# A change to a kernel

A Trainium2 kernel in raw Bass. Each change is traced through the code before it is run; then its result is given, and at the end why.

## The inputs

From the reference program:

~~~python
kernel_name = 'mk_vit_tower_d2_tok_img256_r4_e4b103'
~~~

The reference program's inputs, by name, type and shape:

~~~text
x: float32 [4, 3, 224, 224]
L0_tok_ln1_g: float32 [192]
L0_tok_ln1_b: float32 [192]
L0_tok_W1: float32 [192, 64]
L0_tok_b1: float32 [64]
L0_tok_ln2_g: float32 [64]
L0_tok_ln2_b: float32 [64]
L0_tok_Wp1: float32 [64, 64]
L0_tok_bp1: float32 [64]
L0_tok_lnp_g: float32 [64]
L0_tok_lnp_b: float32 [64]
L0_tok_Wp2: float32 [64, 64]
L0_tok_bp2: float32 [64]
L0_attn_wq: float32 [64, 64]
L0_attn_wk: float32 [64, 64]
L0_attn_wv: float32 [64, 64]
L0_attn_wa: float32 [64, 128]
L0_attn_wg: float32 [64, 64]
L0_attn_wo: float32 [64, 64]
L0_attn_gn_weight: float32 [64]
L0_attn_gn_bias: float32 [64]
L0_attn_bias: float32 [64]
L0_ffn_sW1: float32 [64, 64]
L0_ffn_sb1: float32 [64]
L0_ffn_sW2: float32 [64, 128]
L0_ffn_sb2: float32 [128]
L0_ffn_sW3: float32 [128, 64]
L0_ffn_sb3: float32 [64]
L0_ffn_eW1: float32 [4, 64, 128]
L0_ffn_eb1: float32 [4, 128]
L0_ffn_eW2: float32 [4, 128, 64]
L0_ffn_eb2: float32 [4, 64]
L0_ffn_eW3: float32 [4, 64, 64]
L0_ffn_eb3: float32 [4, 64]
L0_ffn_gW: float32 [64, 4]
L0_ffn_gb: float32 [4]
L1_attn_Q: float32 [8, 32, 64]
L1_attn_K: float32 [8, 32, 64]
L1_attn_VO: float32 [8, 64, 64]
L1_ffn_router_w: float32 [8, 64]
L1_ffn_w1: float32 [8, 64, 64]
L1_ffn_b1: float32 [8, 64]
L1_ffn_w2: float32 [8, 64, 64]
L1_ffn_b2: float32 [8, 64]
~~~

## The kernel

This version passes the check below. Parts that the changes do not touch are left out, as marked.

~~~python
from contextlib import ExitStack
import numpy as np
import concourse.bass as bass
from concourse import mybir
from concourse.alu_op_type import AluOpType as ALU
F32 = mybir.dt.float32
F32R = mybir.dt.float32r
ACT = mybir.ActivationFunctionType
AX = mybir.AxisListType
B, C, IMG, PS = 4, 3, 224, 8
NP = IMG // PS
TOK = NP * NP
HALF = TOK // 2
HCOL = NP // 2
D = 64
FEAT = C * PS * PS
KF = FEAT // 2
REP = 3
# ... lines 19 to 21 left out
REST = HALF % T
OROWS = D + REST
HEADS, R = 8, 32
# ... lines 25 to 35 left out
OJ, OC = 2, HCOL // 2
GROUPS = 7
class Tally:
    def __init__(self, start=0):
        self.n, self.reg = start, 0
    def one(self):
        self.n += 1
        return 1
# ... lines 44 to 48 left out
    before = {t: t.n for t in per}
# ... lines 50 to 57 left out
TABLE_A = [("ident", 128), ("w1_t", FEAT), ("c64", D), ("ln1_g", 2), ("ln1_b", 2), ("b1", 1),
           ("wp1_t", 128), ("wp2_t", 128), ("wo_t", 128), ("wp2", 128),
           ("wg", 128), ("wo", 128), ("sw1", 128), ("ew1", E0 * 128), ("ew2", E0 * D),
           ("ew3", E0 // 2 * D), ("sw2", 2 * 128), ("sw3", D), ("gw", R), ("eb3", 128),
           ("sel0", E0 * 128), ("gb", 2 * E0), ("idx0", E0),
           ("qk", 2 * 2 * 2 * 128), ("vo", HEADS * D), ("fold", D), ("e63", 1),
           ("ln2_g", 1), ("ln2_b", 1), ("bp1", 1),
           ("lnp_g", 1), ("lnp_b", 1), ("bp2", 1), ("gn_w", 1), ("gn_b", 1), ("abias", 1),
           ("sb1", 1), ("eb1", E0), ("sb2", 1), ("eb2", E0 // 2), ("sb3", 1)]
TABLE_B = [("ident", 128), ("center", 128), ("mean", 128), ("router", R), ("mw1", PAIRS * 128),
           ("mw2", PAIRS * D), ("mb2", 128), ("sel1", E1 * 128), ("idx1", E1), ("mb1", PAIRS)]
def columns(table):
    at, out = 0, {}
    for name, n in table:
        out[name] = (at, at + n)
        at += n
    return out, at
COLS_A, WIDTH_A = columns(TABLE_A)
EARLY_A = COLS_A["wp1_t"][0]
COLS_B, WIDTH_B = columns(TABLE_B)
def build(nc, x, table_a, table_b, out):
    ctx = ExitStack()
    with ctx:
        def sem(name):
            return ctx.enter_context(nc.semaphore(name))
        def sb(stack, name, shape, dt=F32):
            return stack.enter_context(nc.sbuf_tensor(name, shape, dt))
        wb = sb(ctx, "wb", [128, WIDTH_B])
        H = sb(ctx, "H", [128, B, HALF])
        xhat = sb(ctx, "xhat", [128, B, HALF])
        eps = sb(ctx, "eps", [128, 1])
        means = sb(ctx, "means", [128, R])
        spread = sb(ctx, "spread", [128, 128])
        VB = sb(ctx, "VB", [128, HEADS, 2 * D + 2])
# ... lines 92 to 94 left out
        mhl = sb(ctx, "mhl", [T, 2 * NT], F32R)
        mT = sb(ctx, "mT", [2 * NT, T], F32R)
        reg1 = ExitStack()
        state = sb(reg1, "state", [128, B, HALF])
        act = sb(reg1, "act", [128, B, HALF])
        sel0r = sb(reg1, "sel0r", [96, E0 // 2, 2, 128], F32R)
        eb3r = sb(reg1, "eb3r", [96, 2, 128], F32R)
# ... lines 102 to 107 stand in the diff
        biasc = sb(reg1, "biasc", [128, 3])
        ycol = sb(reg1, "ycol", [128, 1])
        patches = ExitStack()
        X = sb(patches, "X", [T, C, PS, IMG])
        xn = sb(patches, "xn", [T, 2, 4, FEAT])
        xT = sb(patches, "xT", [KF, 2, 2, 4 * T])
# ... lines 114 to 118 left out
        h1 = sb(reg1, "h1", [128, E0, 2, HALF])
        h2 = sb(reg1, "h2", [128, E0 // 2, 2, HALF])
        s1 = sb(reg1, "s1", [128, HALF])
        s2 = sb(reg1, "s2", [128, 2, HALF])
        gate0 = Gate(lambda n, shape, dt=F32: sb(reg1, n, shape, dt), E0)
        wT0 = sb(reg1, "wT0", [96, HALF], F32R)
        reg1.close()
        reg1 = ExitStack()
        QKH = sb(reg1, "QKH", [128, 2, B * 2, TOK], F32R)
        QKL = sb(reg1, "QKL", [128, 2, B * 2, TOK], F32R)
# ... lines 129 to 146 left out
        reg1.close()
        reg1 = ExitStack()
        sqm = sb(reg1, "sqm", [128, B, HALF])
        rsm = sb(reg1, "rsm", [128, HALF])
        wT1 = sb(reg1, "wT1", [96, B, HALF], F32R)
        mb2r = sb(reg1, "mb2r", [96, 2, 128], F32R)
        sel1r = sb(reg1, "sel1r", [96, PAIRS, 2, 128], F32R)
        gate1 = Gate(lambda n, shape, dt=F32: sb(reg1, n, shape, dt), E1)
        HX = sb(reg1, "HX", [128, B, HALF])
        g1 = sb(reg1, "g1", [128, B, PAIRS, 2, HALF])
        Y = sb(reg1, "Y", [128, B, HALF])
        OT = sb(reg1, "OT", [OJ * NP, B, 2, OC * D])
        reg1.close()
        P = ctx.enter_context(nc.psum_tensor("P", [128, 8, 512], F32))
        def bank(n, w=HALF):
            return P[:, n, 0:w]
        def A(name, rows=128):
            lo, hi = COLS_A[name]
            return wa[0:rows, lo:hi]
        def Bt(name, rows=128):
            lo, hi = COLS_B[name]
            return wb[0:rows, lo:hi]
        def col(name, n=0, rows=128):
            lo = COLS_A[name][0] + n
            return wa[0:rows, lo:lo + 1]
        def square_buf(S):
            return sqm if S == 5 else sq
        def rstd_buf(S):
            return rsm if S == 5 else rs
        TOK2, POOL3, GATE, MOE0, ATT, MOE1 = range(6)
        pixels_in, wa_in, wb_in = sem("pixels_in"), sem("wa_in"), sem("wb_in")
        xf_in = [sem(f"xf_in{b}") for b in range(B)]
        vec_step, act_step = sem("vec_step"), sem("act_step")
        pair_full, pair_done, turned_full, turned_done = sem("pair_full"), sem("pair_done"), sem("turned_full"), sem("turned_done")
        gate_full, gate_used, base_ready = sem("gate_full"), sem("gate_used"), sem("base_ready")
        out_full, out_done = sem("out_full"), sem("out_done")
        w1_full, w1_ready, wp1_full, wp1_ready = sem("w1_full"), sem("w1_ready"), sem("wp1_full"), sem("wp1_ready")
        eps_set, woy_ready, sel0_ready, sel1_ready = sem("eps_set"), sem("woy_ready"), sem("sel0_ready"), sem("sel1_ready")
# ... lines 185 to 190 stand in the diff
        main_full, silu_ready, h0_ready = sem("main_full"), sem("silu_ready"), sem("h0_ready")
        h_ready = sem("h_ready")
        rows_cleared = sem("rows_cleared")
        logits_out, logits_turned = sem("logits_out"), sem("logits_turned")
        logits_full, expo_in, expo_out, gates_ready = (sem("logits_full"), sem("expo_in"), sem("expo_out"),
                                                       sem("gates_ready"))
        hid_full, hid_done = sem("hid_full"), sem("hid_done")
        wbc_full, wbc_done, moe_full = sem("wbc_full"), sem("wbc_done"), sem("moe_full")
        qk_full, qk_hi, qk_lo = sem("qk_full"), sem("qk_hi"), sem("qk_lo")
        qk_raw, pool_hi, qk_split = sem("qk_raw"), sem("pool_hi"), sem("qk_split")
        xv_full, xv_done, ones_set = sem("xv_full"), sem("xv_done"), sem("ones_set")
        slot_in = [sem(f"slot_in{s}") for s in range(4)]
        value_in = [sem(f"value_in{s}") for s in range(4)]
        mrow_in = [sem(f"mrow_in{s}") for s in range(4)]
        max_full, max_done, mhl_ready = sem("max_full"), sem("max_done"), sem("mhl_ready")
        turn_full, turn_done = sem("turn_full"), sem("turn_done")
        st_full, exp_done, av_done, ctx_done = sem("st_full"), sem("exp_done"), sem("av_done"), sem("ctx_done")
        proj_full, proj_done = sem("proj_full"), sem("proj_done")
        added, summed, join_full = sem("added"), sem("summed"), sem("join_full")
        stored = [sem(f"stored{b}") for b in range(B)]
# ... lines 211 to 252 left out
        def half_in_loop(s, u, c):
            return HEAD_HALVES * s + 2 * u + c
        def last_in_bank(j):
            return 2 if j < 2 else RING
        def wait_centred(engine, S, b):
            if S == TOK2:
# ... lines 259 to 268 stand in the diff
            return {TOK2: 3, MOE0: 0}.get(S, 4)
        def rstd_bank(S, b):
            return bank(4 + b if S == TOK2 else b) if S != MOE0 else rows_bank(S, b)
        def main_bank(S, b):
            return bank((4 if S == GATE else 0) + (b + 1) % B)
        LN, EXP, SILU = "natural_log", "exp_and_others", "silu_and_others"
        rows = out.rearrange("b (k i h j cd) d -> b i k h j (cd d)", k=REP, i=NP, h=2, j=OJ)
        def store(queue, b, j):
            queue.wait_ge(out_done, 2 * b + 2)
            for k in range(REP):
                queue.dma_start(rows[b, :, k, :, j, :], OT[j * NP:(j + 1) * NP, b, :, :]).then_inc(stored[b], 16)
        @block.sync
        def _(sync):
# ... lines 282 to 285 left out
            sync.dma_start(wa[:, EARLY_A:WIDTH_A], table_a[:, EARLY_A:WIDTH_A]).then_inc(wb_in, 16)
            sync.dma_start(wb[:, :], table_b).then_inc(wb_in, 16)
            def features_in(b):
                sync.wait_ge(normed, 4 * ATT + b + 1)
                for h in range(2):
                    sync.dma_start(XF[:, b, h * HALF:(h + 1) * HALF],
                                   xhat[h * D:(h + 1) * D, b, :]).then_inc(xf_in[b], 16)
            def fill_stacks(i, s):
                rows = slice(s * R, (s + 1) * R)
                for dst, src in ((Qs[0:R, s, :], QKH[rows, 0, i, :]), (Qs[R:2 * R, s, :], QKH[rows, 0, i, :]),
                                 (Qs[2 * R:3 * R, s, :], QKL[rows, 0, i, :]),
                                 (Ks[0:R, s, :], QKH[rows, 1, i, :]), (Ks[R:2 * R, s, :], QKL[rows, 1, i, :]),
                                 (Ks[2 * R:3 * R, s, :], QKH[rows, 1, i, :])):
                    sync.dma_start(dst.bitcast(F32), src.bitcast(F32)).then_inc(slot_in[s], 16)
            def fill_values(b, group, s):
                sync.dma_start(XVs[:, s, :], XV[:, b, :, :].rearrange("p t d -> p (t d)")).then_inc(value_in[s], 16)
                sync.dma_start(VBs[:, s, :], VB[:, group * 4 + s, :]).then_inc(value_in[s], 16)
# ... lines 303 to 307 left out
            sync.wait_ge(qk_lo, 4)
            fill_stacks(0, 0)
            features_in(1)
            fill_stacks(0, 1)
            features_in(2)
            features_in(3)
# ... lines 314 to 319 stand in the diff
                fill_values(0, 0, s)
            rows_to_stack(0, 1)
            def heads(i, b, group):
                for s in range(4):
                    sync.wait_ge(st_full, HEAD_HALVES * (4 * i + s + 1))
                    fill_stacks(i + 1, s)
# ... lines 326 to 342 left out
        def _(scalar):
            scalar.dma_start(wa[:, 0:EARLY_A], table_a[:, 0:EARLY_A]).then_inc(wa_in, 16)
            steps = Tally()
# ... lines 346 to 348 left out
            def turned_patches(g, p):
                scalar.wait_ge(turned, g + 1)
                for k in range(2):
                    nc.scalar.activation(xT[:, p, k, :], P[0:KF, 2 * p + k, 0:4 * T], ACT.Identity,
                                         bias=col("ln1_b", k, KF), scale=col("ln1_g", k, KF)).then_inc(xT_ready, 1)
            def tokens_out(g, p):
                scalar.wait_ge(patch_full, g + 1)
                nc.scalar.activation(
                    state.rearrange("p b (j i) -> p b j i", i=NP)[:, :, bass.ds(2 * g, 2), :].rearrange("p b j i -> p j b i"),
                    P[:, 4 + p, 0:2 * T].rearrange("p (j i b) -> p j b i", j=2, b=B), ACT.Identity,
                    bias=b1c[:, :]).then_inc(t0_done, 1)
            nc.scalar.preload_act_table_set("sqrt_and_others")
# ... lines 361 to 367 left out
                deviations(g + 1, 1 - p)
                turned_patches(g, p)
                tokens_out(g - 1, 1 - p)
            def two(i):
                cycle(2 * i + 1, 1)
                cycle(2 * i + 2, 0)
# ... lines 374 to 386 stand in the diff
                nc.scalar.preload_act_table_set(EXP)
                scalar.wait_ge(act_step, steps.now())
                nc.scalar.activation(rstd_buf(S)[:, :], rstd_buf(S)[:, :], ACT.Exp, scale=-0.5).then_inc(rstd_ready, 1)
            norm(TOK2)
            norm(POOL3)
            nc.scalar.preload_act_table_set(SILU)
            for b in range(B):
                scalar.wait_ge(normed, 4 * POOL3 + b + 1)
                nc.scalar.activation(act[:, b, :], xhat[:, b, :], ACT.Silu, bias=col("lnp_b"), scale=col("lnp_g"))\
                  .then_inc(silu_ready, 1)
            norm(GATE)
            nc.scalar.preload_act_table_set(SILU)
            for b in range(B):
                scalar.wait_ge(main_full, 2 * B + b + 1)
                nc.scalar.activation(state[:, b, :], bank(b), ACT.Silu).then_inc(silu_ready, 1)
            norm(MOE0)
            def exponents(n):
                scalar.wait_ge(expo_in, n + 1)
                if n == 0:
                    nc.scalar.activation(gate0.ex, gate0.dif, ACT.Exp).then_inc(expo_out, 1)
                elif n == 1:
                    nc.scalar.activation(gate0.e21, gate0.d21, ACT.Exp).then_inc(expo_out, 1)
                else:
                    nc.scalar.activation(gate0.e21, gate0.d21, ACT.Tanh, scale=-0.5).then_inc(expo_out, 1)
            def hidden(key, dst, func, bias=None, rows=128, width=HALF):
                k = HID[key]
                scalar.wait_ge(hid_full, k + 1)
                nc.scalar.activation(dst, P[0:rows, k % 4, 0:width], func, **({} if bias is None else dict(bias=bias)))\
                  .then_inc(hid_done, 1)
            for b in range(B + 1):
                c = b - 1
                if b >= 1:
                    if c >= 1:
                        scalar.wait_ge(moe_full, c)
                    for p in range(E0 // 2):
                        for h in range(2):
                            hidden(("l2", c, p, h), h2[:, p, h, :], ACT.Relu, col("eb2", p))
                            if (c, p, h) == (0, 0, 1):
                                exponents(2)
                    for h in range(2):
                        hidden(("s2", c, h), s2[:, h, :], ACT.Relu, col("sb2"))
                if b < B:
                    hidden(("s1", b), s1[:, :], ACT.Relu, col("sb1"))
                for e in range(E0):
                    if e == ROWS_AT and b >= 1:
                        hidden(("wT", c), wT0[:, :], ACT.Copy, rows=96)
                    if b < B:
                        for h in range(2):
                            hidden(("l1", b, e, h), h1[:, e, h, :], ACT.Relu, col("eb1", e))
# ... lines 436 to 444 left out
            def project_raw(b, n):
                q, g = QK_ORDER[n]
                m = 4 * (b - 1) + n
                for h in range(2):
                    scalar.wait_ge(qk_full, 8 * b + 2 * n + h + 1)
                    nc.scalar.activation(QKL[:, q, 2 * b + g, h * HALF:(h + 1) * HALF].bitcast(F32),
                                         bank(LATER_RING[m % 2][h]), ACT.Copy).then_inc(qk_raw, 1)
# ... lines 452 to 461 left out
            def max_rows(i, s, place):
                n, at = place
                scalar.wait_ge(turn_full, 4 * i + s + 1)
                nc.scalar.activation(mT[:, :], P[0:2 * NT, n, at:at + T], ACT.Copy).then_inc(turn_done, 1)
            for j in range(LEAD):
                if j == 8:
                    max_rows(0, 0, FIRST_ROWS)
                if j in BETWEEN:
                    kind, *at = BETWEEN[j]
                    if kind == "qk":
                        project_raw(*at)
                    else:
                        values_out(*at)
# ... lines 475 to 479 left out
            def context_out(n, first):
# ... lines 481 to 483 left out
                nc.scalar.activation(CT[:, :], bank(6), ACT.Copy).then_inc(ctx_done, 1)
# ... lines 485 to 496 left out
            norm(MOE1)
            nc.scalar.preload_act_table_set("gelu_and_others")
            def gelu(m):
                scalar.wait_ge(pair_full, m + 1)
                n = hidden_pair(m)
                nc.scalar.activation(g1[:, m // PAIRS, m % PAIRS, :, :], P[:, n:n + 2, 0:HALF], ACT.Gelu,
                                     bias=Bt("mb1")[:, m % PAIRS:m % PAIRS + 1]).then_inc(pair_done, 1)
# ... lines 504 to 511 left out
                scalar.wait_ge(out_full, 2 * b + part + 1)
                nc.scalar.activation(OT[:, b, :, :].rearrange("p h (c d) -> p h c d", d=D)[:, :, c0:c1, :],
                                     P[0:OJ * NP, part, 0:(c1 - c0) * 128].rearrange("p (c h d) -> p h c d", h=2, d=D),
                                     ACT.Copy).then_inc(out_done, 1)
            for b in range(B):
                for part in range(2):
                    rows_out_of(b, part)
# ... lines 519 to 524 stand in the diff
                        k = 8 * (b - 1) + 2 * n + h
                        cols = (slice(None), q, 2 * b + g, slice(h * HALF, (h + 1) * HALF))
                        pool.wait_ge(qk_raw, k + 1)
                        nc.gpsimd.tensor_copy(QKH[cols], QKL[cols].bitcast(F32)).then_inc(pool_hi, 1)
                        pool.wait_ge(pool_hi, k + 1)
                        nc.gpsimd.tensor_tensor(QKL[cols], QKL[cols].bitcast(F32), QKH[cols].bitcast(F32), ALU.subtract)\
                          .then_inc(qk_split, 1)
            def add_head(b, h):
                pool.wait_ge(proj_done, HEADS * b + h + 1)
                if h == 0:
                    nc.gpsimd.tensor_copy(OUT[:, b, :], part[:, 0, :]).then_inc(added, 1)
                else:
                    pool.wait_ge(added, HEADS * b + h)
                    nc.gpsimd.tensor_tensor(OUT[:, b, :], OUT[:, b, :], part[:, h % HG % 3, :], ALU.add).then_inc(added, 1)
            for n in range(NH - 1):
                add_head(n // HEADS, n % HEADS)
            pool.wait_ge(join_full, 1)
            nc.gpsimd.memset(gate1.wsp[:, :, :].bitcast(F32), 0.0).then_inc(rows_cleared, 1)
            for b in range(B):
                pool.wait_ge(normed, 4 * MOE1 + b + 1)
                nc.gpsimd.tensor_tensor(HX[:, b, :], H[:, b, :], xhat[:, b, :], ALU.add).then_inc(base_ready, 1)
        @block.tensor
        def _(pe):
            def mm(dst, lhsT, rhs, start=True, stop=True, **more):
                return nc.tensor.matmul(dst, lhsT, rhs, start=start, stop=stop, **more)
            pe.wait_ge(wa_in, 16)
            w1_t = A("w1_t", D)
            for k in range(2):
                mm(P[0:KF, 7, k * D:(k + 1) * D], w1_t[:, k * KF:(k + 1) * KF], A("c64", D))
            for h in range(2):
                last = mm(P[h * D:(h + 1) * D, 7, FEAT:FEAT + 1], A("c64", D), A("b1", D))
            last.then_inc(w1_full, 1)
            def turn(g, p):
                pe.wait_ge(xn_ready, g + 1)
                for q in range(4):
                    for k in range(2):
                        last = nc.tensor.transpose(P[0:KF, 2 * p + k, q * T:(q + 1) * T], xn[:, p, q, k * KF:(k + 1) * KF],
                                                   A("ident", T)[:, 0:T])
# ... lines 563 to 575 left out
                turn(2 * i + 2, 0)
                project(2 * i + 1, 1)
            repeat(pe, 0, 3, {}, two)
            project(6, 0)
            def norm(S, source=None, count=None, meanwhile=None):
                if source is not None:
                    for b in range(B):
# ... lines 583 to 589 stand in the diff
                    for b in range(B):
                        meanwhile(b)
                pe.wait_ge(rstd_ready, S + 1)
                for b in range(B):
                    if S != TOK2:
                        pe.wait_ge(copied, B * (S - POOL3) + b + 1)
# ... lines 596 to 619 stand in the diff
            def token_rows(b):
                if b == B - 1:
                    pe.wait_ge(act_step, GATE + 1)
                mm(main_bank(GATE, b), A("wp2"), act[:, b, :]).then_inc(main_full, 1)
# ... lines 624 to 636 stand in the diff
                mm(main_bank(MOE0, b), woy[:, :], state[:, b, :]).then_inc(main_full, 1)
            norm(MOE0, meanwhile=gated_rows)
            def logits(weights, S):
                for b in range(B):
                    pe.wait_ge(normed, 4 * S + b + 1)
                    last = mm(P[b * R:(b + 1) * R, 4, 0:HALF], weights, xhat[:, b, :])
                last.then_inc(logits_full, 1)
            def turn_logits(gate, n):
                pe.wait_ge(logits_out, n)
                for ct in range(NGT):
                    last = nc.tensor.transpose(P[0:GT, 4, ct * 128:(ct + 1) * 128], gate.lt[:, ct * GT:(ct + 1) * GT], Bt("ident"))
                last.then_inc(logits_turned, 1)
            def bank_of(key, first):
# ... lines 650 to 653 left out
                elif k < size:
                    pe.wait_ge(h_ready, B)
                return n
            def gate_rows(n, wsp, b, full):
                for ct in range(NGT):
                    last = nc.tensor.transpose(P[0:96, n, ct * GT:(ct + 1) * GT], wsp[:, ct * B + b, :].bitcast(F32),
                                               Bt("ident", GT)[:, 0:GT])
                last.then_inc(full, 1)
            ew2 = A("ew2").rearrange("p (e n) -> p e n", e=E0)
            ew3 = A("ew3").rearrange("p (e n) -> p e n", e=E0 // 2)
            sw2 = A("sw2").rearrange("p (h n) -> p h n", h=2)
            ew1 = A("ew1").rearrange("p (e n) -> p e n", e=E0)
            def shared_first(b):
                mm(bank(bank_of(("s1", b), 0)), A("sw1"), xhat[:, b, :]).then_inc(hid_full, 1)
            def first_layer(b, amid=None):
                for e in range(E0):
                    if e == ROWS_AT and amid is not None:
                        amid()
                    for h in range(2):
                        n, rows = bank_of(("l1", b, e, h), 0), slice(h * D, (h + 1) * D)
                        mm(bank(n), ew1[rows, e, :], xhat[rows, b, :]).then_inc(hid_full, 1)
# ... lines 675 to 681 left out
            def rows_of(b):
                if b == 0:
                    pe.wait_ge(gates_ready, 1)
                gate_rows(bank_of(("wT", b), 0), gate0.wsp, b, hid_full)
            def broadcast_gate(sel, rows, n):
                if n >= 2:
                    pe.wait_ge(wbc_done, n - 1)
                mm(bank(WBC_BANKS[n % 2]), sel, rows).then_inc(wbc_full, 1)
            logits(A("gw"), MOE0)
            shared_first(0)
            turn_logits(gate0, 1)
            first_layer(0)
            second_layer(0, 0)
            for b in range(B):
                second_layer(b, 1)
                pe.wait_ge(hid_done, HID["s1", b] + 1)
                for h in range(2):
                    rows = slice(h * D, (h + 1) * D)
                    mm(bank(bank_of(("s2", b, h), 0)), sw2[rows, h, :], s1[rows, :]).then_inc(hid_full, 1)
                if b + 1 < B:
                    shared_first(b + 1)
                    first_layer(b + 1, lambda: rows_of(b))
                else:
# ... lines 705 to 711 stand in the diff
                    pe.wait_ge(h_ready, B + b)
                for part in range(2):
                    mm(bank(7), eb3r[:, part, :], wT0[:, :], part == 0, False, skip_group_check=True)
                for h in range(2):
                    mm(P[h * D:(h + 1) * D, 7, 0:HALF], A("sw3"), s2[:, h, :], False, False, skip_group_check=True)
                for m in range(2, E0):
# ... lines 718 to 726 left out
            norm(ATT, h_ready, lambda b: B + b + 1)
            qk = A("qk").rearrange("p (q g h n) -> p q g h n", q=2, g=2, h=2)
            def project_pair(b, n):
                q, g = QK_ORDER[n]
                m = 4 * (b - 1) + n
                for h in range(2):
# ... lines 733 to 742 left out
                    rows = slice(h * D, (h + 1) * D)
                    mm(bank(banks[h]), qk[rows, q, g, h, :], xhat[rows, b, :]).then_inc(qk_full, 1)
            def turn_values(b):
# ... lines 746 to 752 left out
                for t in range(NT):
                    last = nc.tensor.transpose(P[0:T, XV_BANK, t * D:(t + 1) * D], XF[:, b, t * T:(t + 1) * T],
                                               Bt("ident", D)[:, 0:D])
                last.then_inc(xv_full, 1)
            pe.wait_ge(normed, 4 * ATT + 1)
            for n in range(4):
                project_pair(0, n)
            pe.wait_ge(normed, 4 * ATT + B)
# ... lines 761 to 774 left out
            def max_turn(i, s, place):
                n, at = place
                pe.wait_ge(mhl_ready, 4 * i + s + 1)
                nc.tensor.transpose(P[0:2 * NT, n, at:at + T], mhl[:, :].bitcast(F32), Bt("ident", T)[:, 0:T]).then_inc(turn_full, 1)
# ... lines 779 to 850 left out
            for b in range(B):
                if b < B - 1:
                    pe.wait_ge(added, HEADS * (b + 1))
# ... lines 854 to 859 left out
                for h in range(2):
                    own = slice(h * D, h * D + REST)
# ... lines 862 to 866 left out
            def hidden_layer(m):
                if m >= 2:
                    pe.wait_ge(pair_done, m - 1 if m <= 3 * PAIRS else m)
                for h in range(2):
                    rows = slice(h * D, (h + 1) * D)
# ... lines 872 to 935 left out
        def _(vector):
            steps = Tally()
            def own():
                vector.wait_ge(vec_step, steps.now())
            nc.vector.memset(eps[:, :], EPS).then_inc(eps_set, 1)
            nc.vector.memset(VB[:, :, :], 0.0).then_inc(vec_step, steps.one())
            nc.vector.memset(means[:, :], 0.0).then_inc(vec_step, steps.one())
# ... lines 943 to 946 left out
            def stats(g, p):
                for q in range(4):
                    nc.vector.bn_stats(bst[:, p, q, :], pixels(g, q)).then_inc(vec_step, steps.one())
# ... lines 950 to 953 left out
            def apply(g, p):
                vector.wait_ge(sd_ready, g + 1)
                nc.vector.reciprocal(ri[:, p, :], sd[:, p, :]).then_inc(vec_step, steps.one())
                own()
                for q in range(4):
                    last = nc.vector.tensor_scalar(xn[:, p, q, :].rearrange("p (r w) -> p r w", w=PS), pixels(g, q),
                                                   mv[:, p, q, 0:1], ri[:, p, q:q + 1], ALU.subtract, ALU.mult)
# ... lines 961 to 966 left out
            own()
# ... lines 968 to 977 left out
                cycle(2 * i + 2, 0)
            repeat(vector, 0, 2, {steps: 10}, two)
            cycle(5, 1)
            apply(6, 0)
            def split_weights(hi, lo, w):
                nc.vector.tensor_copy(hi, w).then_inc(vec_step, steps.one())
# ... lines 984 to 996 stand in the diff
                for b in range(B):
# ... lines 998 to 1037 stand in the diff
                    nc.vector.tensor_scalar(H[:, b, :], main_bank(GATE, b), col("bp2"), None, ALU.add).then_inc(h0_ready, 1)
            def gate_out():
                vector.wait_ge(h0_ready, B)
                for b in range(B):
                    vector.wait_ge(main_full, 3 * B + b + 1)
                    nc.vector.scalar_tensor_tensor(H[:, b, :], main_bank(MOE0, b), col("abias"), H[:, b, :], ALU.add, ALU.add)\
                      .then_inc(h_ready, 1)
            norm(GATE, tokenizer_out)
            norm(MOE0, gate_out)
            def tt(o, a, b_, op):
                nc.vector.tensor_tensor(o, a, b_, op).then_inc(vec_step, steps.one())
                own()
            def reduce(o, a, op):
                nc.vector.tensor_reduce(o, a, AX.X, op).then_inc(vec_step, steps.one())
                own()
            def copy_logits(gate, n):
                vector.wait_ge(logits_full, n)
                nc.vector.tensor_copy(gate.lt[:, :], bank(4)).then_inc(logits_out, 1)
            def gating():
                N, E = B * NGT * 2, E0
                gate, idx = gate0, A("idx0", GT).unsqueeze(1).broadcast_to([GT, N, E])
# ... lines 1059 to 1062 left out
                tt(gate.a.rearrange("p (n h) e -> p n (h e)", h=2), lg, A("gb", GT).unsqueeze(1).broadcast_to([GT, N // 2, 2 * E]), ALU.add)
# ... lines 1064 to 1066 left out
                nc.vector.scalar_tensor_tensor(gate.s1[:, :, :], gate.dif, 0.0, idx, ALU.is_equal, ALU.mult)                  .then_inc(vec_step, steps.one())
                own()
                reduce(gate.m[:, :], gate.s1[:, :, :], ALU.max)
                tt(gate.s1[:, :, :], gate.s1[:, :, :], over(gate.m), ALU.is_equal)
                nc.vector.scalar_tensor_tensor(gate.p[:, :, :], gate.s1[:, :, :], -1e30, gate.dif, ALU.mult, ALU.add)                  .then_inc(vec_step, steps.one())
                own()
# ... lines 1073 to 1076 left out
                reduce(gate.v1[:, :], gate.ex, ALU.add)
                nc.vector.reciprocal(gate.v1[:, :], gate.v1[:, :]).then_inc(vec_step, steps.one())
                own()
                vector.wait_ge(expo_out, 2)
                nc.vector.scalar_tensor_tensor(gate.d21, gate.e21, -1.0, gate.v1[:, :], ALU.add, ALU.mult).then_inc(expo_in, 1)
                tt(gate.s2[:, :, :], gate.s2[:, :, :], idx, ALU.mult)
                reduce(gate.m[:, :], gate.s2[:, :, :], ALU.max)
                tt(gate.s2[:, :, :], gate.s2[:, :, :], over(gate.m), ALU.is_equal)
                vector.wait_ge(expo_out, 3)
                nc.vector.tensor_scalar(gate.v1[:, :], gate.e21, 0.5, 0.5, ALU.mult, ALU.add).then_inc(vec_step, steps.one())
                nc.vector.tensor_scalar(gate.v2[:, :], gate.e21, -0.5, 0.5, ALU.mult, ALU.add).then_inc(vec_step, steps.one())
                own()
                tt(gate.s1[:, :, :], gate.s1[:, :, :], over(gate.v1), ALU.mult)
# ... lines 1090 to 1095 stand in the diff
                nc.vector.tensor_tensor(lo, w, hi.bitcast(F32), ALU.subtract).then_inc(gates_ready, 1)
            copy_logits(gate0, 1)
            gating()
            def times_gate(n, buf):
                vector.wait_ge(wbc_full, n + 1)
                nc.vector.tensor_tensor(buf, bank(WBC_BANKS[n % 2]), buf, ALU.mult).then_inc(wbc_done, 1)
            for b in range(B):
# ... lines 1103 to 1105 left out
                nc.vector.scalar_tensor_tensor(H[:, b, :], bank(7), col("sb3"), H[:, b, :], ALU.add, ALU.add)\
                  .then_inc(h_ready, 1)
            norm(ATT)
            for n, (q, g) in enumerate(QK_ORDER):
                for h in range(2):
                    cols = (slice(None), q, g, slice(h * HALF, (h + 1) * HALF))
                    vector.wait_ge(qk_hi, 2 * n + h + 1)
                    nc.vector.tensor_tensor(QKL[cols], bank(FIRST_RING[n % 2][h]), QKH[cols].bitcast(F32), ALU.subtract)\
                      .then_inc(qk_lo, 1)
            def row_max(i, s, t, c, n):
                vector.wait_ge(max_full, HEAD_HALVES * (4 * i + s) + 2 * t + c + 1)
                nc.vector.tensor_reduce(mx[:, s % 2, c, t:t + 1], bank(n)[0:T, :], AX.X, ALU.max)\
                  .then_inc(max_done, 1)
            def minus_max(i, s, turns):
                vector.wait_ge(max_done, 14 * (4 * i + s) + 14)
                nc.vector.tensor_tensor(mxf[:, :], mx[:, s % 2, 0, :], mx[:, s % 2, 1, :], ALU.max).then_inc(vec_step, steps.one())
                own()
                if not (isinstance(turns, int) and turns == 0):
                    vector.wait_ge(turn_full, turns)
                nc.vector.tensor_scalar(mhl[:, 0:NT], mxf[:, :], -1.0, None, ALU.mult).then_inc(vec_step, steps.one())
                own()
                nc.vector.scalar_tensor_tensor(mhl[:, NT:2 * NT], mxf[:, :], -1.0, mhl[:, 0:NT].bitcast(F32),
                                               ALU.mult, ALU.subtract).then_inc(mhl_ready, 1)
            def divide(i, s, first=False):
                got = P[0:OROWS, OUT_BANK, 0:NT * (D + 1)].rearrange("p (t d) -> p t d", d=D + 1)
                vector.wait_ge(proj_full, 4 * i + s + 1)
                nc.vector.reciprocal(zi[:, :], got[:, :, D]).then_inc(vec_step, steps.one())
                own()
                if s == 3:
                    vector.wait_ge(added, 4 * i + 1)
                elif s == 0 and not first:
                    vector.wait_ge(added, 4 * i)
                nc.vector.tensor_tensor(part[:, s % 3, :].rearrange("p (t d) -> p t d", d=D), got[:, :, 0:D],
                                        zi[:, :].unsqueeze(2).broadcast_to([OROWS, NT, D]), ALU.mult).then_inc(proj_done, 1)
# ... lines 1140 to 1161 left out
            nc.vector.tensor_tensor(OUT[:, B - 1, :], OUT[:, B - 1, :], part[:, 0, :], ALU.add).then_inc(summed, 1)
            for b in range(B):
                vector.wait_ge(join_full, b + 1)
                nc.vector.tensor_tensor(H[:, b, :], bank(2 + b), H[:, b, :], ALU.add).then_inc(h_ready, 1)
            def operands():
                nc.vector.tensor_copy(sel1r[:, :, :, :], Bt("sel1", 96).rearrange("p (e h n) -> p e h n", e=PAIRS, h=2))\
                  .then_inc(sel1_ready, 1)
                split_weights(mb2r[:, 0, :], mb2r[:, 1, :], Bt("mb2", 96)).then_inc(sel1_ready, 1)
            norm(MOE1, operands)
            copy_logits(gate1, 2)
            def route():
# ... lines 1173 to 1178 left out
                nc.vector.tensor_copy(gate.p.rearrange("p (n h) e -> p n (h e)", h=2), lg).then_inc(vec_step, steps.one())
# ... lines 1180 to 1182 left out
                nc.vector.scalar_tensor_tensor(gate.s1[:, :, :], gate.p[:, :, :], 0.0, idx, ALU.is_equal, ALU.mult)\
                  .then_inc(vec_step, steps.one())
# ... lines 1185 to 1187 left out
                nc.vector.scalar_tensor_tensor(gate.p[:, :, :], gate.s1[:, :, :], -1e30, gate.p[:, :, :], ALU.mult, ALU.add)\
                  .then_inc(vec_step, steps.one())
# ... lines 1190 to 1197 left out
                nc.vector.tensor_scalar(gate.v1[:, :], gate.e21, 0.5, 0.5, ALU.mult, ALU.add).then_inc(vec_step, steps.one())
                nc.vector.tensor_scalar(gate.v2[:, :], gate.e21, -0.5, 0.5, ALU.mult, ALU.add).then_inc(vec_step, steps.one())
# ... lines 1200 to 1206 left out
                nc.vector.tensor_copy(hi, w).then_inc(vec_step, steps.one())
# ... lines 1208 to 1213 left out
            def block_sum(b):
# ... lines 1215 to 1217 left out
                nc.vector.tensor_tensor(Y[:, b, :].rearrange("p (c j i) -> p c j i", c=OC, j=OJ),
                                        bank(MOE1_BANKS[b % 2]).rearrange(order, c=OC, j=OJ),
                                        HX[:, b, :].rearrange(order, c=OC, j=OJ), ALU.add).then_inc(h_ready, 1)
            for m in range(B * PAIRS):
# ... lines 1222 to 1224 left out
                nc.vector.tensor_tensor(g1[:, b, p, :, :], P[:, n:n + 2, 0:HALF], g1[:, b, p, :, :], ALU.mult).then_inc(gate_used, 1)
# ... lines 1226 to 1238 left out
        self.wsp = tile(f"gate{E}_wsp", [GT, B * NGT, 96], F32R)
def kernel(**inputs):
# ... lines 1241 to 1287 left out
    fold = np.eye(D, dtype=np.float32)
# ... lines 1289 to 1312 left out
    table_b = table(COLS_B, WIDTH_B, common | {
        "router": padded(diag(moe1["router_w"].T)), "mw1": stacked(moe1["w1"].transpose(1, 0, 2)),
        "mw2": moe1["w2"].reshape(PAIRS, 128, D).transpose(1, 0, 2), "mb2": gate_biases(moe1["b2"]),
        "sel1": pair_selectors(E1), "idx1": np.tile(np.arange(E1, 0, -1, dtype=np.float32), (128, 1)),
# ... lines 1317 to 1324 left out
~~~

## The check

Each version is built for the chip and then run in the instruction-level simulator with its race detector on. The run must end, and the outputs must be finite and agree with the reference within bounds. A version can fail by a data race, a semaphore race, a deadlock, NaN or inf, wrong values, a read of memory that it has not written, or a refusal by the build. The simulator fills memory that was never written with NaN and refuses most reads of bytes that still belong to an earlier tile.

## Change 1, to the kernel above

~~~diff
--- before.py
+++ after.py
@@ -102,6 +102,7 @@
         woy = sb(reg1, "woy", [128, 128])
         w1c = sb(reg1, "w1c", [KF, 2, D])
         wp1c = sb(reg1, "wp1c", [128, 128])
+        wp1g = sb(reg1, "wp1g", [128, 128])
         wp2c = sb(reg1, "wp2c", [128, 128])
         woyc = sb(reg1, "woyc", [128, 128])
         b1c = sb(reg1, "b1c", [128, 1])
@@ -185,6 +186,7 @@
         stats_ready, sd_ready, xn_ready = sem("stats_ready"), sem("sd_ready"), sem("xn_ready")
         turned, xT_ready, patch_full, t0_done = sem("turned"), sem("xT_ready"), sem("patch_full"), sem("t0_done")
         vo_full, vb_ready = sem("vo_full"), sem("vb_ready")
+        bias_in, bias_full, rows0_cleared = sem("bias_in"), sem("bias_full"), sem("rows0_cleared")
         means_set, copied, rstd_full = sem("means_set"), sem("copied"), sem("rstd_full")
         centred, squared, var_full, rstd_ready, normed = (sem("centred"), sem("squared"), sem("var_full"),
                                                           sem("rstd_ready"), sem("normed"))
@@ -259,10 +261,14 @@
                 engine.wait_ge(t0_done, GROUPS)
             elif S == POOL3:
                 engine.wait_ge(main_full, b + 1)
+            elif S == MOE0:
+                engine.wait_ge(copied, B * (S - POOL3) + b + 1)
             else:
                 engine.wait_ge(centred, 4 * (S - GATE) + b + 1)
         def bias_of(S):
-            return biasc[:, S - POOL3:S - POOL3 + 1] if S in (POOL3, GATE, MOE0) else None
+            return biasc[:, S - POOL3:S - POOL3 + 1] if S in (POOL3, GATE) else None
+        def squared_by_vector(S):
+            return range(B // 2, B) if S == TOK2 else range(0)
         def rows_bank(S, b):
             return bank(4 + b if S == MOE0 else b)
         def var_bank(S):
@@ -314,6 +320,7 @@
             for s in range(2, 4):
                 fill_stacks(0, s)
             sync.wait_ge(xv_done, 1)
+            sync.wait_ge(vb_ready, 1)
             fill_values(0, 0, 0)
             rows_to_stack(0, 0)
             for s in range(1, 4):
@@ -374,13 +381,18 @@
             repeat(scalar, 0, 2, {}, two)
             cycle(5, 1)
             turned_patches(6, 0)
+            nc.scalar.preload_act_table_set(LN)
             tokens_out(5, 1)
             tokens_out(6, 0)
             def norm(S):
-                nc.scalar.preload_act_table_set(LN)
+                if S != TOK2:
+                    nc.scalar.preload_act_table_set(LN)
                 for b in range(B):
+                    if b in squared_by_vector(S):
+                        continue
                     wait_centred(scalar, S, b)
-                    nc.scalar.activation(square_buf(S)[:, b, :], state[:, b, :] if S == TOK2 else rows_bank(S, b), ACT.Square,
+                    rows = state[:, b, :] if S == TOK2 else xhat[:, b, :] if S == MOE0 else rows_bank(S, b)
+                    nc.scalar.activation(square_buf(S)[:, b, :], rows, ACT.Square,
                                          **({} if bias_of(S) is None else dict(bias=bias_of(S)))).then_inc(squared, 1)
                 scalar.wait_ge(var_full, S + 1)
                 nc.scalar.activation(rstd_buf(S)[:, :], bank(var_bank(S)), ACT.Ln, bias=eps[:, :]).then_inc(act_step, steps.one())
@@ -519,6 +531,8 @@
             store(scalar, B - 1, 1)
         @block.gpsimd
         def _(pool):
+            pool.wait_ge(t0_done, GROUPS)
+            nc.gpsimd.memset(gate0.wsp[:, :, :].bitcast(F32), 0.0).then_inc(rows0_cleared, 1)
             for b in range(1, B):
                 for n, (q, g) in enumerate(QK_ORDER):
                     for h in range(2):
@@ -583,7 +597,7 @@
                         pe.wait_ge(source, count(b))
                         mm(bank(b), Bt("center"), H[:, b, :]).then_inc(centred, 1)
                 for b in range(B):
-                    pe.wait_ge(squared, B * S + b + 1)
+                    pe.wait_ge(squared, B * S + (b + 1 if not len(squared_by_vector(S)) else B))
                     last = mm(P[b * R:(b + 1) * R, var_bank(S), 0:HALF], means[:, :], square_buf(S)[:, b, :])
                 last.then_inc(var_full, 1)
                 if meanwhile is not None:
@@ -596,24 +610,31 @@
                     rows = slice(b * R, (b + 1) * R)
                     mm(rstd_bank(S, b), spread[rows, :], rstd_buf(S)[rows, :]).then_inc(rstd_full, 1)
             pe.wait_ge(wb_in, 32)
-            for h in range(2):
-                last = mm(P[h * D:(h + 1) * D, 0, 0:HEADS * D], A("fold", D), A("vo", D))
-            last.then_inc(vo_full, 1)
-            mm(P[:, 1, 0:128], A("wp1_t"), Bt("center"))
-            mm(P[:, 2, 0:128], A("wp2_t"), Bt("center"))
-            mm(P[:, 2, 128:256], A("wo_t"), Bt("center"))
-            for n, name in enumerate(("bp1", "bp2", "abias")):
-                last = mm(P[:, 1, 128 + n:129 + n], Bt("center"), col(name))
-            last.then_inc(wp1_full, 1)
+            def weights(b):
+                if b == 0:
+                    mm(P[:, 1, 0:128], A("wp1_t"), Bt("center"))
+                    for n, name in enumerate(("bp1", "bp2", "abias")):
+                        last = mm(P[:, 1, 128 + n:129 + n], Bt("center"), col(name))
+                    last.then_inc(wp1_full, 1)
+                elif b == 1:
+                    mm(P[:, 2, 0:128], A("wp2_t"), Bt("center"))
+                    mm(P[:, 2, 128:256], A("wo_t"), Bt("center")).then_inc(wp1_full, 1)
+                elif b == 2:
+                    pe.wait_ge(bias_in, 1)
+                    mm(P[:, 7, 0:1], wp1c[:, :], col("ln2_b")).then_inc(bias_full, 1)
+            def folded(b):
+                if b == 0:
+                    for h in range(2):
+                        last = mm(P[h * D:(h + 1) * D, 5, 0:HEADS * D], A("fold", D), A("vo", D))
+                    last.then_inc(vo_full, 1)
             pe.wait_ge(means_set, 1)
-            norm(TOK2)
-            pe.wait_ge(vb_ready, 1)
+            norm(TOK2, meanwhile=weights)
             pe.wait_ge(wp1_ready, 1)
+            for b in range(B):
+                pe.wait_ge(normed, 4 * TOK2 + b + 1)
+                mm(bank(b), wp1g[:, :], xhat[:, b, :]).then_inc(main_full, 1)
             pe.wait_ge(woy_ready, 1)
-            for b in range(B):
-                pe.wait_ge(normed, 4 * TOK2 + b + 1)
-                mm(bank(b), wp1c[:, :], xhat[:, b, :]).then_inc(main_full, 1)
-            norm(POOL3)
+            norm(POOL3, meanwhile=folded)
             for b in range(B):
                 pe.wait_ge(silu_ready, b + 1)
                 mm(bank(b), wp2c[:, :], act[:, b, :]).then_inc(centred, 1)
@@ -624,13 +645,11 @@
             norm(GATE, meanwhile=token_rows)
             for b in range(B):
                 pe.wait_ge(normed, 4 * GATE + b + 1)
-                mm(bank(b), A("wg"), xhat[:, b, :]).then_inc(main_full, 1)
+                mm(bank(b), A("wg"), act[:, b, :]).then_inc(main_full, 1)
             pe.wait_ge(h0_ready, B)
             for b in range(B):
-                mm(bank(4 + b), Bt("center"), H[:, b, :], True, False)
-            for b in range(B):
                 pe.wait_ge(silu_ready, B + b + 1)
-                mm(bank(4 + b), woyc[:, :], state[:, b, :], False, True).then_inc(centred, 1)
+                mm(bank(4 + b), woyc[:, :], state[:, b, :]).then_inc(centred, 1)
             def gated_rows(b):
                 if b == B - 1:
                     pe.wait_ge(act_step, MOE0 + 1)
@@ -705,7 +724,7 @@
                     rows_of(b)
                 pe.wait_ge(hid_done, HID["wT", b] + 1)
                 if b == 0:
-                    pe.wait_ge(sel0_ready, 1)
+                    pe.wait_ge(sel0_ready, 2)
                 for m in range(2):
                     broadcast_gate(sel0r[:, 0, m, :], wT0[:, :], E0 * b + m)
                 if b >= 1:
@@ -984,13 +1003,21 @@
                 own()
                 return nc.vector.tensor_tensor(lo, w, hi.bitcast(F32), ALU.subtract)
             def norm(S, between=None):
+                for b in squared_by_vector(S):
+                    wait_centred(vector, S, b)
+                    nc.vector.tensor_tensor(square_buf(S)[:, b, :], state[:, b, :], state[:, b, :], ALU.mult).then_inc(squared, 1)
                 if S != TOK2:
                     for b in range(B):
-                        vector.wait_ge(squared, B * S + b + 1)
-                        if bias_of(S) is not None:
-                            ins = nc.vector.tensor_scalar(xhat[:, b, :], rows_bank(S, b), bias_of(S), None, ALU.add)
+                        if S == MOE0:
+                            vector.wait_ge(centred, 4 * (S - GATE) + b + 1)
+                            ins = nc.vector.scalar_tensor_tensor(xhat[:, b, :], rows_bank(S, b), biasc[:, 2:3], xhat[:, b, :],
+                                                                 ALU.add, ALU.add)
                         else:
-                            ins = nc.vector.tensor_copy(xhat[:, b, :], rows_bank(S, b))
+                            vector.wait_ge(squared, B * S + b + 1)
+                            if bias_of(S) is not None:
+                                ins = nc.vector.tensor_scalar(xhat[:, b, :], rows_bank(S, b), bias_of(S), None, ALU.add)
+                            else:
+                                ins = nc.vector.tensor_copy(xhat[:, b, :], rows_bank(S, b))
                         ins.then_inc(copied, 1)
                 if between is not None:
                     between()
@@ -998,40 +1025,40 @@
                     if S != TOK2:
                         vector.wait_ge(copied, B * (S - POOL3) + b + 1)
                     vector.wait_ge(rstd_full, B * S + b + 1)
-                    ins = nc.vector.tensor_tensor(xhat[:, b, :], (state if S == TOK2 else xhat)[:, b, :], rstd_bank(S, b), ALU.mult)
-                    if S == TOK2:
-                        ins.then_inc(vec_step, steps.one())
-                        own()
-                        ins = nc.vector.tensor_scalar(xhat[:, b, :], xhat[:, b, :], col("ln2_g"), col("ln2_b"), ALU.mult, ALU.add)
-                    ins.then_inc(normed, 1)
-            def first_operands():
-                vector.wait_ge(wb_in, 32)
-                own()
-                nc.vector.tensor_copy(means[:, 0:2], Bt("mean")[:, 0:128:D]).then_inc(vec_step, steps.one())
-                for h in range(2):
-                    last = nc.vector.tensor_copy(spread[h * D:(h + 1) * D, :], Bt("sel1", D)[:, 0:128])
-                last.then_inc(means_set, 1)
+                    nc.vector.tensor_tensor((act if S == GATE else xhat)[:, b, :], (state if S == TOK2 else xhat)[:, b, :],
+                                            rstd_bank(S, b), ALU.mult).then_inc(normed, 1)
+            def weights():
+                vector.wait_ge(wp1_full, 1)
+                nc.vector.tensor_copy(wp1c[:, :], P[:, 1, 0:128]).then_inc(bias_in, 1)
+                nc.vector.tensor_scalar(wp1g[:, :], P[:, 1, 0:128], col("ln2_g"), None, ALU.mult)
+                vector.wait_ge(wp1_full, 2)
+                nc.vector.tensor_copy(wp2c[:, :], P[:, 2, 0:128])
+                nc.vector.tensor_copy(biasc[:, :], P[:, 1, 128:131]).then_inc(vec_step, steps.one())
+                vector.wait_ge(bias_full, 1)
+                nc.vector.tensor_scalar(ycol[:, :], col("gn_w"), 0.0, col("gn_b"), ALU.mult, ALU.add).then_inc(vec_step, steps.one())
+                own()
+                nc.vector.tensor_tensor(biasc[:, 0:1], biasc[:, 0:1], P[:, 7, 0:1], ALU.add).then_inc(wp1_ready, 1)
+                nc.vector.tensor_scalar(woy[:, :], A("wo"), ycol[:, :], None, ALU.mult)
+                nc.vector.tensor_scalar(woyc[:, :], P[:, 2, 128:256], ycol[:, :], None, ALU.mult).then_inc(woy_ready, 1)
+            def later_operands():
                 vector.wait_ge(vo_full, 1)
                 for h in range(2):
                     part_ = slice(h * D, (h + 1) * D)
                     at = h * (D + 1)
-                    nc.vector.tensor_copy(VB[part_, :, at:at + D], P[part_, 0, 0:HEADS * D].rearrange("p (e d) -> p e d", d=D))
+                    nc.vector.tensor_copy(VB[part_, :, at:at + D], P[part_, 5, 0:HEADS * D].rearrange("p (e d) -> p e d", d=D))
                     last = nc.vector.tensor_copy(VB[part_, :, at + D], wa[part_, COLS_A["e63"][0]:COLS_A["e63"][1]].broadcast_to([D, HEADS]))
                 last.then_inc(vb_ready, 1)
-                vector.wait_ge(wp1_full, 1)
-                nc.vector.tensor_copy(wp1c[:, :], P[:, 1, 0:128])
-                nc.vector.tensor_copy(wp2c[:, :], P[:, 2, 0:128])
-                nc.vector.tensor_copy(biasc[:, :], P[:, 1, 128:131]).then_inc(wp1_ready, 1)
-                nc.vector.tensor_scalar(ycol[:, :], col("gn_w"), 0.0, col("gn_b"), ALU.mult, ALU.add).then_inc(vec_step, steps.one())
-                own()
-                nc.vector.tensor_scalar(woy[:, :], A("wo"), ycol[:, :], None, ALU.mult)
-                nc.vector.tensor_scalar(woyc[:, :], P[:, 2, 128:256], ycol[:, :], None, ALU.mult).then_inc(woy_ready, 1)
                 nc.vector.tensor_copy(sel0r[:, :, :, :], A("sel0", 96).rearrange("p (e h n) -> p e h n", e=E0 // 2, h=2))\
                   .then_inc(sel0_ready, 1)
-                nc.vector.memset(gate0.wsp[:, :, :].bitcast(F32), 0.0).then_inc(vec_step, steps.one())
-                split_weights(eb3r[:, 0, :], eb3r[:, 1, :], A("eb3", 96))
-            norm(TOK2, first_operands)
-            norm(POOL3)
+                split_weights(eb3r[:, 0, :], eb3r[:, 1, :], A("eb3", 96)).then_inc(sel0_ready, 1)
+            vector.wait_ge(wb_in, 32)
+            own()
+            nc.vector.tensor_copy(means[:, 0:2], Bt("mean")[:, 0:128:D]).then_inc(vec_step, steps.one())
+            for h in range(2):
+                last = nc.vector.tensor_copy(spread[h * D:(h + 1) * D, :], Bt("sel1", D)[:, 0:128])
+            last.then_inc(means_set, 1)
+            norm(TOK2, weights)
+            norm(POOL3, later_operands)
             def tokenizer_out():
                 for b in range(B):
                     vector.wait_ge(main_full, B + b + 1)
@@ -1090,6 +1117,7 @@
                 tt(gate.s2[:, :, :], gate.s2[:, :, :], over(gate.v2), ALU.mult)
                 tt(gate.p[:, :, :], gate.s1[:, :, :], gate.s2[:, :, :], ALU.add)
                 w = gate.p.rearrange("p (n h) e -> p n (h e)", h=2)
+                vector.wait_ge(rows0_cleared, 1)
                 hi, lo = gate.wsp[:, :, 0:2 * E], gate.wsp[:, :, 32:32 + 2 * E]
                 nc.vector.tensor_copy(hi, w).then_inc(vec_step, steps.one())
                 own()
~~~

### Trace

1. The hunks in order.
 - SBUF gains `wp1g` [128,128], and semaphores `bias_in`, `bias_full`, `rows0_cleared` appear.
 - `wait_centred` for MOE0 now waits `copied`; `bias_of` drops MOE0; `squared_by_vector(TOK2)` is range(2,4).
 - Sync waits `vb_ready` before `fill_values`.
 - Scalar moves the LN preload ahead of the last two `tokens_out`, skips b=2,3 in TOK2, and squares `xhat` in MOE0.
 - GpSimd clears `gate0.wsp` after `t0_done`.
 - PE waits `squared` 4 in TOK2. Weight folding moves into `weights` (banks 1, 2, 7) and `folded` (bank 5). `wp1g` replaces `wp1c`, `wg` reads `act`, and the `center`@H term goes.
 - `sel0_ready` is awaited at 2.
 - Vector squares TOK2 b=2,3, adds into `xhat` in MOE0, writes GATE's normed result to `act`, and splits its operands into `weights` and `later_operands`. It waits `rows0_cleared` before writing `wsp`.

2. `squared` now has two incrementers. In TOK2 scalar gives 2 and vector gives 2; can a PE wait pass on the wrong ones? The wait is `B * S + (b + 1 if not len(...) else B)` = 4 for every b, so all four are needed. POOL3 waits 5..8, and the fifth increment, one of scalar's, needs `main_full` 1, which PE gives only after TOK2's `normed`. No foreign increment can fill 1..4.

3. Vector's squares read `state` after `t0_done` 7, scalar's last write. Where `sq` lies is in left-out lines; if it shares bytes with the patches, `t0_done` 7 follows project(6), hence all turns and all `xT` reads, and through the turns' `xn_ready` waits vector's own `apply` reads. The same chain covers the GpSimd memset of `gate0.wsp`. Vector waits `rows0_cleared` 1 before the first `hi` write, and PE's `gates_ready` comes after that, so the cleared columns are ordered too.

4. Start of vector: `wb_in` 32 then `own()` covers the `means` memset; `means_set` follows the `means` and `spread` copies. PE waits `wb_in` and `means_set`, neither depending on PE's later work. No cycle.

5. The `weights` handshake, as a possible deadlock. PE: var matmuls (bank 3), weights(0) → `wp1_full` 1, weights(1) → 2, weights(2) waits `bias_in` 1. Vector: waits `wp1_full` 1, copies `wp1c` → `bias_in`, scales `wp1g`, waits 2, copies `wp2c` and `biasc`, waits `bias_full`. Each wait is met by an instruction already reached on the other side. Then PE waits `rstd_ready`, given by scalar after `var_full`. It closes.

6. Bank collisions in step 5. The Trainium skill's PSUM page says two engines on one bank and quadrant collide even on disjoint columns. Bank 1 is written by weights(0) only, before `wp1_full` 1. Bank 2 is written by weights(1) before count 2, while vector reads bank 1. Bank 7 is read after `bias_full`. The earlier contents of banks 0–3 were read by scalar's `turned_patches`, which precede `t0_done`. Next writers: `mm(bank(b), wp1g...)` waits `normed` b+1, and vector's `normed` comes after the `woyc` read of bank 2 on its FIFO queue. Bank 3 was read by Ln before `rstd_ready`.

7. Values of the folding. Formerly xhat = g·n + β and the row was wp1cᵀxhat. Now `wp1g` scales each partition (the input dimension of lhsT) by `ln2_g`, and P[:,7,0:1] = wp1cᵀ·`ln2_b` goes into `biasc[:,0:1]`. Both `biasc`'s copy and `ycol` raise `vec_step`, and `own()` sits before the in-place add, so the read-after-write hazard of the VectorE page is covered. One PSUM input only: legal. `biasc` column 0 reaches scalar through `wp1_ready` → PE → `main_full`.

8. `folded` writes bank 5 in POOL3. Before it, bank 5 was `rstd_bank(TOK2,1)`, read before `normed` 2, which PE awaited. POOL3 uses banks 0–3 for rows and 4 for variance. Vector reads bank 5 in `later_operands`, before POOL3's `normed`; token_rows(0) in GATE writes bank(4+1)=5 only after `squared`, hence silu, hence that `normed`. Vector's wait on `vo_full` comes after its POOL3 copies, and PE reaches `folded` after `squared` alone, so nothing is circular. `vb_ready` is now taken by sync before `VBs` is filled. `sel0_ready` gets 1 from `sel0r` and 1 from the `eb3r` split, matching 2.

9. GATE puts its normed result into `act`, whose readers are wp2c and token_rows. Is `act` overwritten too early? Vector waits `rstd_full` 4·2+b+1; PE issues those matmuls after all four token_rows, and the Trainium skill's TensorE page says matmuls complete in program order. So every old read is finished. `mm(bank(b), A("wg"), act[:, b, :])` waits `normed` 4·2+b+1. Correct.

10. What does `xhat` hold for MOE0? GATE's copy wrote bank(b)+`biasc[:,1:2]`, the centred H0, and normalising no longer overwrites it. MOE0 adds woyc·state and `biasc[:,2:3]`, centred abias. That equals the removed center@H plus woyc plus bias. Vector had waited `copied` for these writes in GATE.

11. MOE0 ordering: `centred` counts 4+b+1 match `4*(S-GATE)+b+1`. Scalar squares `xhat` after `copied` 9..12; PE waits `squared` 13..16, then `copied`, then writes rstd into bank 4+b. Vector rewrites `xhat` after `rstd_full`, which follows all squares. Scalar no longer reads bank 4+b, so vector reads alone. Banks 4..7 were freed by `h0_ready` 4, still awaited. Variance goes to bank 0 after scalar's Silu (`silu_ready`).

12. Scalar's `tokens_out` now runs Identity after the LN preload. The Trainium skill counts cheap functions such as identity among every set's fillers, so values stand.

13. Remaining: `wp1g` costs 512 bytes a partition; the total cannot be formed. Left-out lines may wait on `vec_step`, but the printed uses go through `steps.now()`, so the dropped increments are counted consistently.

14. No fault was found. The riskiest new access is GATE's write over `act`, closed by `vector.wait_ge(rstd_full, B * S + b + 1)` behind the token rows on PE. The forecast is that this version passes.

Verdict before the run: it passes the check (chance of passing: 85 in 100).

### Result

The version failed with a data race.

~~~text
PsumBankConflict: PSUM bank conflict (core 0): PE WRITE(P) and the earlier DVE READ(P) both use PSUM bank 7, partitions 0-31, and nothing orders them: the earlier instruction is DVE instruction #109 and engine PE is only synchronized with DVE instructions through #104.
Prior Instruction I-4127 : DVE TensorTensor wait:S[vec_step]>=40 out=[dt.float32@biasc_set:[[3, 128], [1, 1]]] in=[dt.float32@biasc_set:[[3, 128], [1, 1]], dt.float32@P_set+3584:[[4096, 128], [1, 1]]] op=AluOpType.add  update:S[wp1_ready]++1
Current Instruction I-1789 :  PE Matmult out=[dt.float32@P_set+3584:[[4096, 128], [1, 392]]] in=[dt.float32@rs_set+37632:[[392, 32], [1, 392]], dt.float32@spread_set+12288:[[128, 32], [1, 128]]] start_tensor_calc=True stop_tensor_calc=True tile_size=(32, 128) tile_position=(96, 0)  update:S[rstd_full]++1
~~~

## Trying a fix

The earlier access is DVE #109, the `biasc[:, 0:1]` add, reading `P[:, 7, 0:1]`. The current one is PE's spread matmul: offset 3584 is 7·512, tile row 96 is b=3, and `rstd_bank(TOK2, 3)` is `bank(7)`. PE last waited on `bias_in`, raised by the `wp1c` copy. Counting back over the `ycol`, `biasc`, `wp2c` and `wp1g` writes makes that copy #104. `rstd_ready` comes from scalar and does not cover #109; PE awaits `wp1_ready` only after `norm(TOK2)`. The change's `mm(P[:, 7, 0:1], ...)` placed the product there. A repair needs a wait before that rstd matmul, or another bank. Bank 0 is free since `folded` took the value product to bank 5, and its next writer, the `wp1g` matmul, already follows `wp1_ready`. The other `weights` banks, 1 and 2, and bank 5 are rewritten only after their DVE reads.

~~~diff
--- before.py
+++ after.py
@@ -622,5 +622,5 @@
                 elif b == 2:
                     pe.wait_ge(bias_in, 1)
-                    mm(P[:, 7, 0:1], wp1c[:, :], col("ln2_b")).then_inc(bias_full, 1)
+                    mm(P[:, 0, 0:1], wp1c[:, :], col("ln2_b")).then_inc(bias_full, 1)
             def folded(b):
                 if b == 0:
@@ -1038,5 +1038,5 @@
                 nc.vector.tensor_scalar(ycol[:, :], col("gn_w"), 0.0, col("gn_b"), ALU.mult, ALU.add).then_inc(vec_step, steps.one())
                 own()
-                nc.vector.tensor_tensor(biasc[:, 0:1], biasc[:, 0:1], P[:, 7, 0:1], ALU.add).then_inc(wp1_ready, 1)
+                nc.vector.tensor_tensor(biasc[:, 0:1], biasc[:, 0:1], P[:, 0, 0:1], ALU.add).then_inc(wp1_ready, 1)
                 nc.vector.tensor_scalar(woy[:, :], A("wo"), ycol[:, :], None, ALU.mult)
                 nc.vector.tensor_scalar(woyc[:, :], P[:, 2, 128:256], ycol[:, :], None, ALU.mult).then_inc(woy_ready, 1)
~~~

During TOK2 the variance is in bank 3, rstd in banks 4 to 7 and folded weights in banks 1 and 2, so bank 0 has no other user. Its older reader, `turned_patches(6, 0)`, precedes `t0_done` and the awaited squares, as for bank 1. No count or space changes. The remaining risk is a second fault behind this one, such as the early `gate0.wsp` memset, whose memory neighbours rest on left-out lines. Chance of passing: 83 in 100.

The patched version passed the check.

The pass confirms that both edits together clear the conflict and that no second fault showed; the patched version was not run on a chip. The patch cures the fault and gives up nothing: no wait is added and the folding stays. One phrase is wrong: after "PE last waited on `bias_in`" comes `pe.wait_ge(rstd_ready, S + 1)`; `bias_in` is its last wait on vector.

## Why change 1 failed

The PSUM page's rule decides: two engines on one bank and quadrant need ordering, since the hardware does not arbitrate. An overlap would raise PSUM_COLLISION and can corrupt data. If the matmul finished before the add read, there would be no collision, but the add would take the matmul's output in place of the bias product. A chip is exposed to both, depending on timing (not run). Before the change the folded products lay in banks 0 to 2, outside TOK2's banks 3 to 7, and PE awaited `vb_ready`, `wp1_ready` and `woy_ready` before rewriting them.

The trace in hindsight. Step 6 went wrong: "Bank 7 is read after `bias_full`." That orders the read after the write, but nobody asked who writes bank 7 next. The step's list of next writers covers banks 0 to 3 only. Step 8 even used the mapping, noting that bank 5 "was `rstd_bank(TOK2,1)`"; the same line gives bank 7 for b=3. Step 5 also ended its walk at `rstd_ready`, given by scalar, without asking what that leaves unordered.

Step 6's account of bank 2 is sound. Step 14 therefore chose the wrong riskiest access, and its forecast of a pass was wrong; the trace named no fault at all.

To carry over. When a result is parked in a PSUM bank inside an existing phase, list the later accesses by other engines than the reader's to the same bank and quadrants, with the index worked out for every b, and find what orders each behind the reader's completion.
